# A change to a kernel

A Trainium2 kernel in raw Bass. Each change is traced through the code before it is run; then its result is given, and at the end why.

## The inputs

From the reference program:

~~~python
kernel_name = 'mk_cond_resid_d4_seqx_r8_0f8b9c'
~~~

The reference program's inputs, by name, type and shape:

~~~text
x: float32 [8, 128, 512]
itok_B_0_23: int32 [8]
itok_B_0_15: int32 [8]
itok_B_3_7: int32 [8]
itok_Bx16_0_63: int32 [8, 16]
itok_B_207_1644: int32 [8]
L0_cond_W: float32 [512, 512]
L0_cond_b: float32 [512]
L0_cond_lora_As: float32 [32, 512, 16]
L0_cond_lora_Bs: float32 [32, 16, 512]
L1_cond_weight: float32 [16, 512, 512]
L2_cond_A: float32 [8, 512, 16]
L2_cond_B: float32 [8, 16, 512]
L3_cond_Wq: float32 [4096, 512]
L3_cond_Wk: float32 [1024, 512]
L3_cond_Wv: float32 [1024, 512]
L3_cond_Wo: float32 [512, 4096]
L3_cond_q_norm_w: float32 [128]
L3_cond_k_norm_w: float32 [128]
L3_cond_k_cache: float32 [64, 32, 8, 128]
L3_cond_v_cache: float32 [64, 32, 8, 128]
~~~

## The kernel

This version passes the check below. Parts that the changes do not touch are left out, as marked.

~~~python
from contextlib import ExitStack
import numpy as np
import concourse.bass as bass
from concourse import mybir
ALU = mybir.AluOpType
ACT = mybir.ActivationFunctionType
F32 = mybir.dt.float32
F32R = mybir.dt.float32r
I32 = mybir.dt.int32
P = 128
B = 8
HID = 512
KT = HID // P
RANK = 16
SLOTS0, SLOTS1, SLOTS2 = 32, 16, 8
HQ, HK, D = 32, 8, 128
GROUP = HQ // HK
PAGES, PSIZE, NPP = 64, 32, 16
CACHE = NPP * PSIZE
CCH = CACHE // P
CH = CCH + 1
KEYS = CACHE + P
ROWS_PER_PAGE = PSIZE // CCH
UNITS = HK * B
WQKV = GROUP * D + 2 * D
WCOLS = KT * WQKV + GROUP * HID
WCH = WCOLS // B
AHEAD = B + 1
THETA = 10000.0
EPS = 1e-06
SCALE = 1.0 / float(np.sqrt(D))
LORA_SCALE = 2.0
NEG = -1e30
TWO_PI = 2.0 * np.pi
TURN_A = 6.28125
TURN_B = float(np.float32(np.round((TWO_PI - TURN_A) * 2.0**21) / 2.0**21))
TURN_C = float(TWO_PI - TURN_A - TURN_B)
ROUND_MAGIC = 1.5 * 2.0**23
PI_BELOW = float(np.nextafter(np.float32(np.pi), np.float32(0.0)))
def build(nc, x, x_t, ids0, ids1, ids2, table, lens, w0_t, bias0, lora_a, lora_b, w1_t, w2_b, w2_a,
          w_qkvo, q_norm, k_norm, k_rows, v_rows, inv_freq, row_in_table, ident_in, out):
    ctx = ExitStack()
    with ctx:
        def sem(name):
            return ctx.enter_context(nc.semaphore(name))
        def sb(name, shape, dt=F32, scope=ctx):
            return scope.enter_context(nc.sbuf_tensor(name, shape, dt))
        def pb(name, shape, scope=ctx):
            return scope.enter_context(nc.psum_tensor(name, shape, F32))
# ... lines 50 to 55 left out
        cos_k = sb("cos_k", [P, B, D])
        sin_k = sb("sin_k", [P, B, D])
# ... lines 58 to 66 left out
        xt_dram = nc.dram_tensor("xt_split", [B, P, 2, HID], F32).ap()
# ... lines 68 to 72 left out
        def w_home(chunk):
            return ((chunk >> 3) & 1) * WCOLS + (chunk & 7) * WCH
        w_hi_flat = w_hi[:, :, :].rearrange("p s c -> p (s c)")
        w_lo_flat = w_lo[:, :, :].rearrange("p s c -> p (s c)")
        def weight_high(copy, chunk, raw):
            return copy(w_hi_flat[:, bass.ds(w_home(chunk), WCH)], raw)
        def weight_low(chunk, raw):
            hi = w_hi_flat[:, bass.ds(w_home(chunk), WCH)]
            lo = w_lo_flat[:, bass.ds(w_home(chunk), WCH)]
            return nc.gpsimd.tensor_tensor(lo, raw, hi.bitcast(F32), ALU.subtract)
        with ExitStack() as p1:
            def slot(s):
                return s % 2
            def turns_of_slot(i, s):
                return i + s // 2 + 1
# ... lines 88 to 92 left out
            xbt = sb("xbt", [P, 2, HID], scope=p1)
# ... lines 94 to 115 left out
            wk_row = sb("wk_row", [P, D], scope=p1)
            wq_signed = sb("wq_signed", [P, D], scope=p1)
            wk_signed = sb("wk_signed", [P, D], scope=p1)
            row_f = sb("row_f", [P, B], scope=p1)
            sin_t = sb("sin_t", [P, B, D // 2], scope=p1)
# ... lines 121 to 132 left out
            def psem(name):
                return ctx.enter_context(nc.semaphore(name))
# ... lines 135 to 137 left out
                [psem(f"{name}_{which}") for which in ("even", "odd")] for name in ("x_in", "xt_in", "ab0_in", "w1_in", "ab2_in"))
            ones_set = psem("ones_set")
            w0_hi_out, w0_lo_out = psem("w0_hi_out"), psem("w0_lo_out")
            xt_hi_out, xt_lo_out = psem("xt_hi_out"), psem("xt_lo_out")
            base_done, h0_done, h0_out, l0_done, x1_out = (psem(s) for s in ("base_done", "h0_done", "h0_out", "l0_done", "x1_out"))
            t1_done, t1_out, l1_done, x2_out = (psem(s) for s in ("t1_done", "t1_out", "l1_done", "x2_out"))
            t2_done, t2_out, h2_done, h2_out = (psem(s) for s in ("t2_done", "t2_out", "h2_done", "h2_out"))
            l2_done, x3_out, y_out, t3_done = (psem(s) for s in ("l2_done", "x3_out", "y_out", "t3_done"))
            t3_hi, t3_lo, xt_stored = (psem(s) for s in ("t3_hi", "t3_lo", "xt_stored"))
            tab8_set, pool_step, arg_set, trig_done = (psem(s) for s in ("tab8_set", "pool_step", "arg_set", "trig_done"))
            w_first_in = [psem(f"w_first_in_{which}") for which in ("even", "odd")]
            def one(t, at):
                return t[bass.ds(at, 1)].rearrange("a p k r -> p (a k) r") if len(t.shape) == 4 else t[bass.ds(at, 1)].rearrange("a p c -> (a p) c")
        with ExitStack() as p2:
            kt_hi = sb("kt_hi", [P, KEYS], F32R, scope=p2)
            kt_lo = sb("kt_lo", [P, KEYS], F32R, scope=p2)
            v_hi = sb("v_hi", [P, CH, D], F32R, scope=p2)
            v_lo = sb("v_lo", [P, CH, D], F32R, scope=p2)
            qt_hi = sb("qt_hi", [P, GROUP * P], F32R, scope=p2)
            qt_lo = sb("qt_lo", [P, GROUP * P], F32R, scope=p2)
            prob = sb("prob", [P, GROUP, KEYS], scope=p2)
            pt_hi = sb("pt_hi", [P, CH, GROUP * P], F32R, scope=p2)
            pt_lo = sb("pt_lo", [P, CH, GROUP * P], F32R, scope=p2)
            ot_hi = sb("ot_hi", [P, GROUP * P], F32R, scope=p2)
            ot_lo = sb("ot_lo", [P, GROUP * P], F32R, scope=p2)
            rot_a = sb("rot_a", [P, GROUP + 1, D], scope=p2)
            rot_b = sb("rot_b", [P, GROUP + 1, D], scope=p2)
            rot = sb("rot", [P, GROUP + 1, D], scope=p2)
            key_sum = sb("key_sum", [P, D], scope=p2)
            mask = sb("mask", [P, KEYS], scope=p2)
            junk = sb("junk", [P, GROUP + 1, D], scope=p2)
            sq = sb("sq", [P, GROUP + 1], scope=p2)
            var = sb("var", [P, GROUP + 1], scope=p2)
            rstd = sb("rstd", [P, GROUP + 1], scope=p2)
            q_gain = sb("q_gain", [P, GROUP], scope=p2)
            low = sb("low", [P, GROUP], scope=p2)
            total = sb("total", [P, GROUP], scope=p2)
            inv = sb("inv", [P, GROUP], scope=p2)
            ps_s = pb("ps_s", [P, 3 * 512], p2)
            ps_ring = pb("ps_ring", [P, 2, 512], p2)
            ps_q = pb("ps_q", [P, 512], p2)
            ps_kv = pb("ps_kv", [P, 512], p2)
            ps_o = pb("ps_o", [P, 512], p2)
            def psem(name):
                return ctx.enter_context(nc.semaphore(name))
# ... lines 183 to 193 left out
            pv_done, ot_hi_out, ot_lo_out = psem("pv_done"), psem("ot_hi_out"), psem("ot_lo_out")
            out_proj, y_added, out_in = psem("out_proj"), psem("y_added"), psem("out_in")
            MIDDLE = KEYS - (512 - P)
            CUTS = ((KEYS - MIDDLE, KEYS), (0, KEYS - MIDDLE)), ((0, MIDDLE), (MIDDLE, KEYS))
            def score_slot(h):
                return P + (h % 2) * KEYS
            with nc.Block() as block:
                @block.sync
                def _(sp):
                    def first_input(i, s, first=False, start=False):
                        e, at = 2 * i + s, slot(s)
                        if not first:
                            sp.wait_ge(l0_done, e - 1)
                            sp.nop(nofuse=True)
                        if not start:
                            sp.dma_start(xbt[:, at, :], one(x_t, e)).then_inc(xt_in[at], 16)
                        id0 = sp.value_load(ids[0:1, 0, bass.ds(e, 1)], min_val=0, max_val=SLOTS0 - 1)
                        sp.dma_start(a0[:, at, :, :], one(lora_a, id0)).then_inc(ab0_in[at], 16)
                        sp.dma_start(b0[0:RANK, at, :], one(lora_b, id0)).then_inc(ab0_in[at], 16)
                        if not first:
                            sp.wait_ge(x1_out, e - 1)
                            sp.nop(nofuse=True)
                        sp.dma_start(xb[:, at, :], one(x, e)).then_inc(x_in[at], 16)
                    def second_weights(i, s, first=False):
                        e, at = 2 * i + s, slot(s)
# ... lines 219 to 221 left out
                        id1 = sp.value_load(ids[0:1, 1, bass.ds(e, 1)], min_val=0, max_val=SLOTS1 - 1)
                        sp.dma_start(w1[:, at, :, :], one(w1_t, id1)).then_inc(w1_in[at], 16)
                    def third_adapter(i, s, first=False):
                        e, at = 2 * i + s, slot(s)
                        if not first:
                            sp.wait_ge(l2_done, e - 1)
                            sp.nop(nofuse=True)
                        id2 = sp.value_load(ids[0:1, 2, bass.ds(e, 1)], min_val=0, max_val=SLOTS2 - 1)
                        sp.dma_start(b2[:, at, :, :], one(w2_b, id2)).then_inc(ab2_in[at], 16)
                        sp.dma_start(a2[:, at, :], one(w2_a, id2)).then_inc(ab2_in[at], 16)
                    sp.dma_start(xbt[:, 0, :], one(x_t, 0)).then_inc(xt_in[0], 16)
                    for k in range(KT):
                        sp.dma_start(w0_raw[:, k, :], w0_t[:, k, :]).then_inc(w0_in[k], 16)
                    sp.wait_ge(ids_in, 16)
                    first_input(0, 0, first=True, start=True)
                    for at in (0, 1):
                        sp.dma_start(b0[RANK:RANK + 1, at, :], bias0).then_inc(bias_in, 16)
                    sp.dma_start(ids[:, 1, :], ids1).then_inc(other_ids_in, 16)
                    sp.dma_start(ids[:, 2, :], ids2).then_inc(other_ids_in, 16)
                    sp.dma_start(ident[:, :], ident_in).then_inc(ident_in_place, 16)
                    sp.wait_ge(other_ids_in, 32)
                    second_weights(0, 0, first=True)
                    first_input(0, 1, first=True)
                    def layers(i, s, input_next=True, weights_next=True, first=False, start=False):
                        if input_next:
                            first_input(i, s + 2)
                        if weights_next:
                            second_weights(i, s + 1, first=start)
                        third_adapter(i, s, first=first)
# ... lines 251 to 259 left out
                    def step(n, weights, last, finished):
                        if not last:
                            sp.wait_ge(kv_proj, n + 1)
                            sp.nop(nofuse=True)
                            sp.dma_start(x_s[:, :, :].bitcast(F32), xt_dram[bass.ds((n + 1) & 7, 1), :, :, :].rearrange("a p s c -> p (a s) c")).then_inc(x_s_in, 16)
                        if weights:
                            sp.wait_ge(w_split, n + AHEAD)
                            sp.dma_start(w_raw[:, 0, :], w_qkvo[bass.ds(n + AHEAD, 1), :, :].rearrange("a p c -> p (a c)")).then_inc(w_raw_in, 16)
                        if finished:
                            sp.wait_ge(y_added, n)
                            sp.nop(nofuse=True)
                            sp.dma_start(out[bass.ds((n - 1) & 7, 1), :, :].rearrange("a p c -> p (a c)"),
                                         y[:, bass.ds((n - 1) & 7, 1), :].rearrange("p a c -> p (a c)")).then_inc(out_in, 16)
# ... lines 273 to 283 left out
                def _(pool):
                    steps = [0]
                    def step(ins):
                        steps[0] += 1
                        ins.then_inc(pool_step, 1)
                        pool.wait_ge(pool_step, steps[0])
                    nc.gpsimd.iota(pos[:, :], [[1, CCH], [CCH, P]], base=0, channel_multiplier=0,
                                   allow_small_or_imprecise_dtypes=True)
# ... lines 292 to 296 left out
                    pool.dma_start(wq_row[:, :], q_norm.partition_broadcast(P)).then_inc(tables_in, 16)
                    pool.dma_start(wk_row[:, :], k_norm.partition_broadcast(P)).then_inc(tables_in, 16)
                    step(nc.gpsimd.iota(row_f[:, :], [[0, B]], base=0, channel_multiplier=1,
                                        allow_small_or_imprecise_dtypes=True))
# ... lines 301 to 326 left out
                    def load_chunk(j, at):
                        pool.dma_start(w_raw[:, at, :], one(w_qkvo, 2 * j + at)).then_inc(w_first_in[at], 16)
# ... lines 329 to 348 left out
                    def gather(row, raw, rows, arrived):
                        pool.nop(nofuse=True)
                        nc.gpsimd.indirect_dma_start(
                            raw[:, :], None, rows, bass.IndirectOffsetOnAxis(row[:, 0:1], axis=0)).then_inc(arrived, 16)
# ... lines 353 to 358 left out
                    def next_keys(u):
                        pool.wait_ge(kc_turned, u)
                        next_rows(u)
                        gather(row_s, k_raw, k_rows, k_in)
                    def sum_queries(u, first=False):
                        pool.wait_ge(q_rotated, u + 1)
                        if not first:
                            pool.wait_ge(rot_turned, u)
                        nc.gpsimd.tensor_tensor(rot[:, 0:GROUP, :], rot_a[:, 0:GROUP, :], rot_b[:, 0:GROUP, :], ALU.add).then_inc(q_summed, 1)
                    def norm_factors(u):
                        pool.wait_ge(var_done, u + 1)
                        nc.gpsimd.tensor_tensor(rstd[:, :], var[:, :], neg_half[:, :], ALU.pow).then_inc(rstd_done, 1)
                    def step(n, weights, last, first=False):
                        vl = v_lo[:, 0:CCH, :].rearrange("p c d -> p (c d)")
                        vh = v_hi[:, 0:CCH, :].rearrange("p c d -> p (c d)")
                        pool.wait_ge(v_hi_out, n + 1)
                        nc.gpsimd.tensor_tensor(vl, v_raw[:, :], vh.bitcast(F32), ALU.subtract).then_inc(v_split, 1)
                        if not last:
                            pool.wait_ge(v_split, n + 1)
                            gather(row_s, v_raw, v_rows, v_in)
                        if weights:
                            pool.wait_ge(w_rounded, n + AHEAD + 1)
                            weight_low(n + AHEAD, w_raw[:, 0, :]).then_inc(w_split, 1)
                        if not last:
                            sum_queries(n + 1)
                            norm_factors(n + 1)
# ... lines 385 to 396 left out
                def _(act):
                    def copy(dst, src):
                        return nc.scalar.activation(dst, src, ACT.Copy)
                    act.dma_start(ids[:, 0, :], ids0).then_inc(ids_in, 16)
                    def input_high(i, s, first=False):
                        act.wait_ge(xt_in[slot(s)], 16 * turns_of_slot(i, s))
                        if not first:
                            act.wait_ge(base_done, 2 * i + s)
                        copy(xbt_hi[:, :], xbt[:, slot(s), :]).then_inc(xt_hi_out, 1)
                    def lora_high(e, first=False):
                        act.wait_ge(h0_done, e + 1)
                        if not first:
                            act.wait_ge(l0_done, e)
                        nc.scalar.activation(h0[0:RANK, :], ps_h0[0:RANK, 0:P], ACT.Copy, scale=LORA_SCALE).then_inc(h0_out, 1)
# ... lines 411 to 415 left out
                    def second_turned(e, first=False):
                        act.wait_ge(t2_done, e + 1)
                        if not first:
                            act.wait_ge(h2_done, e)
                        copy(x2t[:, :], ps_t2[:, :]).then_inc(t2_out, 1)
                    def second_low_rank(e, first=False):
                        act.wait_ge(h2_done, e + 1)
                        if not first:
                            act.wait_ge(l2_done, e)
                        copy(h2[:, :], ps_h2[0:RANK, 0:P]).then_inc(h2_out, 1)
                    def third_turned(e, first=False):
                        act.wait_ge(t3_done, e + 1)
                        if not first:
                            act.wait_ge(xt_stored, 16 * e)
                        copy(x3t[:, 0, :], ps_t3[:, :]).then_inc(t3_hi, 1)
                    def store(e):
                        act.wait_ge(t3_lo, e + 1)
                        act.dma_start(one(xt_dram, e), x3t[:, :, :].bitcast(F32)).then_inc(xt_stored, 16)
                    def layers(i, s, t2=True, t1=True, stored=True, h0_next=True, input_next=True, first=False, second=False):
                        t = 2 * i + s
                        if t2:
                            second_turned(t - 1, first=second)
                        if t1:
                            first_turned(t, first=first)
                        if stored:
                            store(t - 2)
                        if t2:
                            second_low_rank(t - 1, first=second)
                        if h0_next:
                            lora_high(t + 1)
                        if input_next:
                            input_high(i, s + 2)
                        if t2:
                            third_turned(t - 1, first=second)
# ... lines 450 to 457 left out
                    with act.Fori(1, B // 2 - 1) as i:
                        layers(i, 0)
                        layers(i, 1)
                    act.wait_ge(arg_set, 1)
                    nc.scalar.activation(sin_t[:, :, :], sin_arg, ACT.Sin)
                    nc.scalar.activation(cos_t[:, :, :], cos_arg, ACT.Sin).then_inc(trig_done, 1)
                    layers(B // 2 - 1, 0, input_next=False)
                    layers(B // 2 - 1, 1, h0_next=False, input_next=False)
                    nc.scalar.activation(exp_warm[:, :], ident[:, 0:1], ACT.Exp)
                    def copy(dst, src):
                        return nc.scalar.activation(dst, src, ACT.Copy)
                    def square(src, h):
                        nc.scalar.activation(junk[:, h, :], src, ACT.Square, accum_out=sq[:, h:h + 1]).then_inc(sq_done, 1)
                    def query_squares(u, heads, first=False):
                        act.wait_ge(q_rotated, u + 1)
                        if not first:
                            act.wait_ge(var_done, u)
                        for h in heads:
                            square(ps_q[:, h * D:(h + 1) * D], h)
                    def key_squares(u):
                        act.wait_ge(kv_proj, u + 1)
                        square(ps_kv[:, 0:D], GROUP)
                    def scale_key(u):
                        act.wait_ge(key_summed, u + 1)
                        act.wait_ge(rstd_done, u + 1)
                        nc.scalar.activation(rot[:, GROUP, :], key_sum[:, :], ACT.Copy, scale=rstd[:, GROUP:GROUP + 1]).then_inc(key_scaled, 1)
                    def cached_high(u, first=False):
                        act.wait_ge(kc_turned, u + 1)
                        if not first:
                            act.wait_ge(scores, GROUP * u)
                        copy(kt_hi[:, 0:CACHE], ps_ring[:, 0, :]).then_inc(kc_hi_out, 1)
                    def rotated_high(u):
                        act.wait_ge(rot_turned, u + 1)
                        copy(qt_hi[:, :], ps_q[:, :])
                        copy(kt_hi[:, CACHE:KEYS], ps_kv[:, 2 * D:3 * D]).then_inc(qt_hi_out, 1)
                    def out_high(u):
                        act.wait_ge(pv_done, u + 1)
                        copy(ot_hi[:, :], ps_o[:, :]).then_inc(ot_hi_out, 1)
                    def exps(n, h):
                        act.wait_ge(low_done, GROUP * n + h + 1)
                        nc.scalar.activation(prob[:, h, :], prob[:, h, :], ACT.Exp, bias=low[:, h:h + 1], scale=-1.0,
                                             accum_out=total[:, h:h + 1]).then_inc(exp_done, 1)
                    def normalize(n, h):
                        act.wait_ge(inv_done, GROUP * n + h + 1)
                        nc.scalar.activation(prob[:, h, :], prob[:, h, :], ACT.Copy, scale=inv[:, h:h + 1]).then_inc(prob_done, 1)
                    def chunk_high(n, c, bank):
                        act.wait_ge(p_turned, CH * n + c + 1)
                        copy(pt_hi[:, c, :], ps_ring[:, bank, :]).then_inc(pt_hi_out, 1)
                    def step(n, last, first=False):
                        if not first:
                            out_high(n - 1)
                        exps(n, 0)
                        exps(n, 1)
                        act.wait_ge(kv_proj, n + 1)
                        copy(v_hi[:, CCH, :], ps_kv[:, D:2 * D]).then_inc(vn_hi_out, 1)
                        normalize(n, 0)
                        normalize(n, 1)
                        if not last:
                            cached_high(n + 1)
                        exps(n, 2)
                        exps(n, 3)
                        normalize(n, 2)
                        normalize(n, 3)
                        if not last:
                            query_squares(n + 1, (0, 1))
                        chunk_high(n, 0, 1)
                        chunk_high(n, 1, 0)
                        if not last:
                            query_squares(n + 1, (2, 3))
                            key_squares(n + 1)
                        chunk_high(n, 2, 1)
                        if not last:
                            scale_key(n + 1)
                        chunk_high(n, 3, 0)
                        chunk_high(n, 4, 1)
                        if not last:
                            rotated_high(n + 1)
                    second_turned(B - 1)
                    store(B - 2)
                    second_low_rank(B - 1)
                    query_squares(0, range(GROUP), first=True)
                    key_squares(0)
                    third_turned(B - 1)
                    store(B - 1)
                    scale_key(0)
                    cached_high(0, first=True)
                    rotated_high(0)
                    step(0, False, first=True)
                    with act.Fori(1, UNITS - 1) as n:
                        step(n, False)
                    step(UNITS - 1, True)
                    out_high(UNITS - 1)
                @block.tensor
                def _(pe):
                    def turn(dst, src, done):
                        for k in range(KT):
                            mm = nc.tensor.transpose(dst[:, k * P:(k + 1) * P], src[:, k * P:(k + 1) * P], ident[:, :])
                        mm.then_inc(done, 1)
# ... lines 556 to 575 left out
                    def lora_out(e, at):
                        pe.wait_ge(h0_out, e + 1)
                        nc.tensor.matmul(ps_l0[:, :], h0[:, :], b0[:, at, :], start=False, stop=True).then_inc(l0_done, 1)
# ... lines 579 to 586 left out
                    def layer_2_in(i, s):
                        at = slot(s)
                        pe.wait_ge(t2_out, 2 * i + s + 1)
                        pe.wait_ge(ab2_in[at], 32 * turns_of_slot(i, s))
                        for k in range(KT):
                            mm = nc.tensor.matmul(ps_h2[0:RANK, 0:P], b2[:, at, k, :], x2t[:, k * P:(k + 1) * P],
                                                  start=(k == 0), stop=(k == KT - 1))
                        mm.then_inc(h2_done, 1)
                    def layer_2_out(e, at):
                        pe.wait_ge(h2_out, e + 1)
                        nc.tensor.matmul(ps_l2[:, :], h2[:, :], a2[:, at, :], start=True, stop=True).then_inc(l2_done, 1)
                    def layers(i, s, l0=True, l1=True, l2=True, second=False):
                        t = 2 * i + s
                        if l2:
                            pe.wait_ge(x2_out, t)
                            turn(ps_t2, x2[:, slot(s - 1), :], t2_done)
                        if l1:
                            pe.wait_ge(x1_out, t + 1)
                            turn(ps_t1, x1[:, slot(s), :], t1_done)
                        if l0:
                            base(t + 1)
                        if l2:
                            layer_2_in(i, s - 1)
                        if l0:
                            lora_in(i, s + 1)
                        if l1:
                            layer_1(i, s)
                        if l2:
                            layer_2_out(t - 1, slot(s - 1))
                        if l0:
                            lora_out(t + 1, slot(s + 1))
                        if l2:
                            pe.wait_ge(x3_out, t)
                            if not second:
                                pe.wait_ge(t3_lo, t - 1)
                            turn(ps_t3, x3, t3_done)
# ... lines 623 to 635 left out
                    def weight_rows(unit, at, size):
                        home = ((unit >> 3) & 1) * WCOLS + at
                        return w_hi_flat[:, bass.ds(home, size)], w_lo_flat[:, bass.ds(home, size)]
# ... lines 639 to 643 left out
                    def project_queries(u, first=False):
                        pe.wait_ge(x_s_in, 16 * (u + 1))
                        if not first:
                            pe.wait_ge(w_split, ((u >> 3) << 3) + B)
                            pe.wait_ge(qt_lo_out, u)
                        project(ps_q[:, :], u, 0, GROUP * D, (0, 1))
                    def project_queries_rest(u):
                        project(ps_q[:, :], u, 0, GROUP * D, (2, 3)).then_inc(q_proj, 1)
                    def project_new_key(u, first=False):
                        if not first:
                            pe.wait_ge(vn_lo_out, u)
                        project(ps_kv[:, 0:2 * D], u, GROUP * D, 2 * D, (0,))
                    def project_new_key_rest(u):
                        project(ps_kv[:, 0:2 * D], u, GROUP * D, 2 * D, (1, 2, 3)).then_inc(kv_proj, 1)
                    def turn_cached(u):
                        pe.wait_ge(k_in, 16 * (u + 1))
                        for c in range(CCH):
                            mm = nc.tensor.transpose(ps_ring[:, 0, c * P:(c + 1) * P], k_raw[:, c * D:(c + 1) * D], ident[:, :])
                        mm.then_inc(kc_turned, 1)
                    def turn_rotated(u):
                        pe.wait_ge(q_summed, u + 1)
                        pe.wait_ge(key_scaled, u + 1)
                        for h in range(GROUP):
                            nc.tensor.transpose(ps_q[:, h * P:(h + 1) * P], rot[:, h, :], ident[:, :])
                        nc.tensor.transpose(ps_kv[:, 2 * D:3 * D], rot[:, GROUP, :], ident[:, :]).then_inc(rot_turned, 1)
                    def score_pair(n, pair):
                        pe.wait_ge(low_done, GROUP * n + 2 * pair)
# ... lines 671 to 692 left out
                    def values(n, c):
                        pe.wait_ge(pt_lo_out, CH * n + c + 1)
                        mm = three(ps_o[:, :], (v_hi[:, c, :], v_lo[:, c, :]), (pt_hi[:, c, :], pt_lo[:, c, :]),
                                   c == 0, c == CH - 1)
                        if c == CH - 1:
                            mm.then_inc(pv_done, 1)
                    def step(n, last, first=False):
                        pe.wait_ge(qt_lo_out, n + 1)
                        pe.wait_ge(kc_lo_out, n + 1)
                        score_pair(n, 0)
                        if not last:
                            project_queries(n + 1)
                            turn_cached(n + 1)
                        score_pair(n, 1)
                        if not last:
                            project_queries_rest(n + 1)
                        if not first:
                            put_out(n - 1)
                        if not last:
                            project_new_key(n + 1)
                        turn_probs(n, 0, 1)
                        pe.wait_ge(kc_lo_out, n + 1 if last else n + 2)
                        turn_probs(n, 1, 0)
                        if not last:
                            project_new_key_rest(n + 1)
                        pe.wait_ge(v_split, n + 1)
                        pe.wait_ge(vn_lo_out, n + 1)
                        if not first:
                            pe.wait_ge(y_added, n)
                        pe.wait_ge(pt_lo_out, CH * n + 1)
                        turn_probs(n, 2, 1)
                        values(n, 0)
                        pe.wait_ge(pt_lo_out, CH * n + 2)
                        turn_probs(n, 3, 0)
                        values(n, 1)
                        pe.wait_ge(pt_lo_out, CH * n + 3)
                        turn_probs(n, 4, 1)
                        if not last:
                            turn_rotated(n + 1)
                        values(n, 2)
                        values(n, 3)
                        values(n, 4)
                    pe.wait_ge(w_split, B)
                    pe.wait_ge(x2_out, B)
                    turn(ps_t2, x2[:, slot(B - 1), :], t2_done)
                    project_queries(0, first=True)
                    layer_2_in(B // 2 - 1, 1)
                    project_queries_rest(0)
                    layer_2_out(B - 1, slot(B - 1))
                    project_new_key(0, first=True)
                    project_new_key_rest(0)
                    pe.wait_ge(x3_out, B)
                    pe.wait_ge(t3_lo, B - 1)
                    turn(ps_t3, x3, t3_done)
                    turn_cached(0)
                    turn_rotated(0)
                    step(0, False, first=True)
                    with pe.Fori(1, UNITS - 1) as n:
                        step(n, False)
                    step(UNITS - 1, True)
                    put_out(UNITS - 1)
                @block.vector
                def _(dve):
                    def rest(dst, src, high):
                        return nc.vector.tensor_tensor(dst, src, high.bitcast(F32), ALU.subtract)
                    def input_low(i, s):
                        dve.wait_ge(xt_hi_out, 2 * i + s + 1)
                        rest(xbt_lo[:, :], xbt[:, slot(s), :], xbt_hi[:, :]).then_inc(xt_lo_out, 1)
                    def third_turned(e):
                        dve.wait_ge(t3_hi, e + 1)
                        rest(x3t[:, 1, :], ps_t3[:, :], x3t[:, 0, :]).then_inc(t3_lo, 1)
                    def first_sum(i, s):
                        dve.wait_ge(l0_done, 2 * i + s + 1)
                        dve.wait_ge(x_in[slot(s)], 16 * turns_of_slot(i, s))
                        nc.vector.tensor_tensor(x1[:, slot(s), :], ps_l0[:, :], xb[:, slot(s), :], ALU.add).then_inc(x1_out, 1)
                    def second_sum(e, at):
                        dve.wait_ge(l1_done, e + 1)
                        nc.vector.tensor_tensor(x2[:, at, :], ps_l1[:, :], x1[:, at, :], ALU.add).then_inc(x2_out, 1)
                    def third_sum(e, at, first=False):
                        dve.wait_ge(l2_done, e + 1)
                        if not first:
                            dve.wait_ge(y_out, e)
                        nc.vector.tensor_tensor(x3[:, :], ps_l2[:, :], x2[:, at, :], ALU.add).then_inc(x3_out, 1)
                    def keep_sum(e):
                        dve.wait_ge(x3_out, e + 1)
                        nc.vector.tensor_copy(y[:, bass.ds(e, 1), :].rearrange("p a c -> p (a c)"), x3[:, :]).then_inc(y_out, 1)
                    def rotary_tables(w, signed, cs, sn):
                        half = D // 2
                        def wide(w, cut):
                            return w[:, cut].rearrange("p (b d) -> p b d", b=1).broadcast_to([P, B, half])
                        for here, there in ((slice(0, half), slice(half, D)), (slice(half, D), slice(0, half))):
                            nc.vector.tensor_tensor(cs[:, :, here], cos_t[:, :, :], wide(w, here), ALU.mult)
                            nc.vector.tensor_tensor(sn[:, :, here], sin_t[:, :, :], wide(signed, there), ALU.mult)
                    def layers(i, s, l0=True, l1=True, l2=True, input_next=True, second=False):
                        t = 2 * i + s
                        if input_next:
                            input_low(i, s + 2)
                        if l1:
                            second_sum(t, slot(s))
                        if l2:
                            dve.wait_ge(x2_out, t)
                            third_sum(t - 1, slot(s - 1), first=second)
                        if l0:
                            dve.wait_ge(x2_out, t)
                            first_sum(i, s + 1)
                        if l2:
                            keep_sum(t - 1)
                        if l2:
                            third_turned(t - 1)
                    nc.vector.memset(h0[:, :], 1.0).then_inc(ones_set, 1)
                    input_low(0, 0)
                    for k in range(KT):
                        dve.wait_ge(w0_hi_out, k + 1)
                        rest(w0_lo[:, k, :], w0_raw[:, k, :], w0_hi[:, k, :]).then_inc(w0_lo_out, 1)
                    input_low(0, 1)
                    first_sum(0, 0)
                    dve.wait_ge(tables_in, 16 * 6)
                    nc.vector.tensor_scalar(tab8[:, :], tab_i[:, :], float(ROWS_PER_PAGE), None, ALU.mult).then_inc(tab8_set, 1)
                    dve.wait_ge(tab8_set, 1)
                    nc.vector.tensor_tensor(
                        row_id[:, :].rearrange("p (g b) -> p g b", g=HK), part_row[:, :].rearrange("p (g b) -> p g b", g=HK),
                        tab8[:, :].rearrange("p (g b) -> p g b", g=1).broadcast_to([P, HK, B]), ALU.add).then_inc(row_id_set, 1)
                    layers(0, 0, l2=False)
                    layers(0, 1, second=True)
                    with dve.Fori(1, B // 2 - 1) as i:
                        layers(i, 0)
                        layers(i, 1)
                    layers(B // 2 - 1, 0, input_next=False)
                    dve.wait_ge(trig_done, 1)
                    rotary_tables(wq_row, wq_signed, cos_q, sin_q)
                    layers(B // 2 - 1, 1, l0=False, input_next=False)
                    rotary_tables(wk_row, wk_signed, cos_k, sin_k)
                    def rest(dst, src, high):
                        return nc.vector.tensor_tensor(dst, src, high.bitcast(F32), ALU.subtract)
                    def set_mask(u):
                        nc.vector.tensor_scalar(mask[:, 0:CACHE], pos[:, :], len_f[:, bass.ds(u & 7, 1)], NEG,
                                                ALU.is_ge, ALU.mult).then_inc(mask_set, 1)
                    def swap(src, heads):
                        return src.rearrange("p (h s d) -> p h s d", h=heads, s=2)
                    def halves(u, table, heads):
                        for o in (0, D // 2):
                            yield slice(o, o + D // 2), slice(D // 2 - o, D - o), table[:, bass.ds(u & 7, 1), o:o + D // 2].broadcast_to([P, heads, D // 2])
                    def rotate_queries(u, first=False):
                        dve.wait_ge(q_proj, u + 1)
                        if not first:
                            dve.wait_ge(q_summed, u)
                        q = ps_q[:, :].rearrange("p (h d) -> p h d", h=GROUP)
                        nc.vector.tensor_tensor(rot_a[:, 0:GROUP, :], q, cos_q[:, bass.ds(u & 7, 1), :].broadcast_to([P, GROUP, D]), ALU.mult)
                    def rotate_queries_rest(u):
                        q = ps_q[:, :].rearrange("p (h d) -> p h d", h=GROUP)
                        for here, there, sines in halves(u, sin_q, GROUP):
                            ins = nc.vector.tensor_tensor(rot_b[:, 0:GROUP, here], q[:, :, there], sines, ALU.mult)
                        ins.then_inc(q_rotated, 1)
                    def variances(u, first=False):
                        dve.wait_ge(sq_done, (GROUP + 1) * (u + 1))
                        if not first:
                            dve.wait_ge(rstd_done, u)
                        nc.vector.tensor_scalar(var[:, :], sq[:, :], 1.0 / D, EPS, ALU.mult, ALU.add).then_inc(var_done, 1)
                    def rotate_key(u, first=False):
                        if not first:
                            dve.wait_ge(key_scaled, u)
                        key = ps_kv[:, 0:D].rearrange("p (h d) -> p h d", h=1)
                        nc.vector.tensor_tensor(rot_a[:, GROUP:, :], key, cos_k[:, bass.ds(u & 7, 1), :], ALU.mult)
                        for here, there, sines in halves(u, sin_k, 1):
                            ins = nc.vector.tensor_tensor(rot_b[:, GROUP:, here], key[:, :, there], sines, ALU.mult)
                        ins.then_inc(key_rotated, 1)
                        dve.wait_ge(key_rotated, u + 1)
                        nc.vector.tensor_tensor(key_sum[:, :], rot_a[:, GROUP, :], rot_b[:, GROUP, :], ALU.add).then_inc(key_summed, 1)
                    def gains(u, first=False):
                        dve.wait_ge(rstd_done, u + 1)
                        nc.vector.tensor_scalar(q_gain[:, :], rstd[:, 0:GROUP], -SCALE, None, ALU.mult).then_inc(gain_done, 1)
                    def values_high(n, first=False):
                        dve.wait_ge(v_in, 16 * (n + 1))
                        if not first:
                            dve.wait_ge(pv_done, n)
                        nc.vector.tensor_copy(v_hi[:, 0:CCH, :].rearrange("p c d -> p (c d)"), v_raw[:, :]).then_inc(v_hi_out, 1)
                    def weights_high(n):
                        dve.wait_ge(w_raw_in, 16 * (n + 1))
                        weight_high(nc.vector.tensor_copy, n + AHEAD, w_raw[:, 0, :]).then_inc(w_rounded, 1)
                    def cached_low(u):
                        dve.wait_ge(kc_hi_out, u + 1)
                        rest(kt_lo[:, 0:CACHE], ps_ring[:, 0, :], kt_hi[:, 0:CACHE]).then_inc(kc_lo_out, 1)
                    def rotated_low(u):
                        dve.wait_ge(qt_hi_out, u + 1)
                        rest(qt_lo[:, :], ps_q[:, :], qt_hi[:, :])
                        rest(kt_lo[:, CACHE:KEYS], ps_kv[:, 2 * D:3 * D], kt_hi[:, CACHE:KEYS]).then_inc(qt_lo_out, 1)
                    def out_low(u):
                        dve.wait_ge(ot_hi_out, u + 1)
                        rest(ot_lo[:, :], ps_o[:, :], ot_hi[:, :]).then_inc(ot_lo_out, 1)
# ... lines 882 to 887 left out
                    def inverse(n, h):
                        dve.wait_ge(exp_done, GROUP * n + h + 1)
                        nc.vector.reciprocal(inv[:, h:h + 1], total[:, h:h + 1]).then_inc(inv_done, 1)
                    def add_out(u):
                        dve.wait_ge(out_proj, u + 1)
                        yb = y[:, bass.ds(u & 7, 1), :].rearrange("p a c -> p (a c)")
                        nc.vector.tensor_tensor(yb, ps_o[:, :], yb, ALU.add).then_inc(y_added, 1)
                    def chunk_low(n, c, bank):
                        dve.wait_ge(pt_hi_out, CH * n + c + 1)
                        rest(pt_lo[:, c, :], ps_ring[:, bank, :], pt_hi[:, c, :]).then_inc(pt_lo_out, 1)
                    def step(n, weights, last, first=False):
                        if not first:
                            out_low(n - 1)
                        dve.wait_ge(mask_set, n + 1)
                        dve.wait_ge(gain_done, n + 1)
                        if not first:
                            dve.wait_ge(p_turned, CH * n)
                        lowest(n, 0)
                        lowest(n, 1)
                        inverse(n, 0)
                        values_high(n, first)
                        inverse(n, 1)
                        dve.wait_ge(vn_hi_out, n + 1)
                        rest(v_lo[:, CCH, :], ps_kv[:, D:2 * D], v_hi[:, CCH, :]).then_inc(vn_lo_out, 1)
                        if weights:
                            weights_high(n)
                        lowest(n, 2)
                        lowest(n, 3)
                        if not last:
                            cached_low(n + 1)
                        inverse(n, 2)
                        if not last:
                            rotate_queries(n + 1)
                        inverse(n, 3)
                        if not last:
                            rotate_queries_rest(n + 1)
                        if not first:
                            add_out(n - 1)
                        if not last:
                            dve.wait_ge(low_done, GROUP * (n + 1))
                            set_mask(n + 1)
                        chunk_low(n, 0, 1)
                        chunk_low(n, 1, 0)
                        if not last:
                            variances(n + 1)
                            rotate_key(n + 1)
                        chunk_low(n, 2, 1)
                        chunk_low(n, 3, 0)
                        chunk_low(n, 4, 1)
                        if not last:
                            gains(n + 1)
                            rotated_low(n + 1)
                    dve.wait_ge(x2_out, B)
                    third_sum(B - 1, slot(B - 1))
                    rotate_queries(0, first=True)
                    rotate_queries_rest(0)
                    keep_sum(B - 1)
                    variances(0, first=True)
                    rotate_key(0, first=True)
                    third_turned(B - 1)
                    nc.vector.memset(mask[:, CACHE:], 0.0)
                    set_mask(0)
                    gains(0)
                    cached_low(0)
                    rotated_low(0)
                    step(0, True, False, first=True)
                    with dve.Fori(1, UNITS - AHEAD) as n:
                        step(n, True, False)
                    with dve.Fori(UNITS - AHEAD, UNITS - 1) as n:
                        step(n, False, False)
                    step(UNITS - 1, False, True)
                    out_low(UNITS - 1)
                    add_out(UNITS - 1)
def kernel(x, itok_B_0_23, itok_B_0_15, itok_B_3_7, itok_Bx16_0_63, itok_B_207_1644, L0_cond_W, L0_cond_b,
# ... lines 962 to 965 left out
    def tiles(a):
        a = np.asarray(a)
        a = a.reshape(*a.shape[:-2], KT, P, a.shape[-1])
        return np.moveaxis(a, -3, -2)
    def swap(a):
        return np.swapaxes(np.asarray(a), -1, -2)
# ... lines 972 to 977 left out
    def cache_rows(a):
        a = np.asarray(a).reshape(PAGES, ROWS_PER_PAGE, CCH, HK, D)
        return a.transpose(3, 0, 1, 2, 4).reshape(HK * PAGES * ROWS_PER_PAGE, CCH * D)
# ... lines 981 to 986 left out
        "x_t": tiles(swap(x)).reshape(B, P, HID),
# ... lines 988 to 1010 left out
    for name, a in arrays.items():
        a = np.ascontiguousarray(a)
        sent[f"{name}_dram"] = a
        args.append(nc.dram_tensor(f"{name}_dram", a.shape, mybir.dt.from_np(a.dtype), kind="ExternalInput").ap())
    args.append(nc.dram_tensor("out_dram", (B, P, HID), F32, kind="ExternalOutput").ap())
# ... lines 1016 to 1019 left out
~~~

## The check

Each version is built for the chip and then run in the instruction-level simulator with its race detector on. The run must end, and the outputs must be finite and agree with the reference within bounds. A version can fail by a data race, a semaphore race, a deadlock, NaN or inf, wrong values, a read of memory that it has not written, or a refusal by the build. The simulator fills memory that was never written with NaN and refuses most reads of bytes that still belong to an earlier tile. The race detector takes semaphore waits and drains, with what follows from them, as order. Queue order serves between TensorE's matmuls and transposes, except in the row-tile case below; on another engine it does not order a compute instruction's write after an earlier compute instruction's read, whatever the distance. It also counts as data races, when nothing orders them, two engines on one PSUM bank and 32-partition quadrant, reads included; two matmuls from different row tiles of one tiling mode into one bank and quadrant; and two Pool instructions in which different Q7 cores both read or both write the same 16 partitions, the cores being counted from each operand's start partition. A wait on an engine's compute instruction covers its earlier compute instructions. Most reads of SBUF or PSUM bytes last written under another tensor's name are refused, padding included.

## Change 1, to the kernel above

~~~diff
--- before.py
+++ after.py
@@ -149,27 +149,27 @@
             def one(t, at):
                 return t[bass.ds(at, 1)].rearrange("a p k r -> p (a k) r") if len(t.shape) == 4 else t[bass.ds(at, 1)].rearrange("a p c -> (a p) c")
         with ExitStack() as p2:
+            rot_a = sb("rot_a", [P, GROUP + 1, D], scope=p2)
+            rot_b = sb("rot_b", [P, GROUP + 1, D], scope=p2)
+            rot = sb("rot", [P, GROUP + 1, D], scope=p2)
+            key_sum = sb("key_sum", [P, D], scope=p2)
+            junk = sb("junk", [P, GROUP + 1, D], scope=p2)
+            sq = sb("sq", [P, GROUP + 1], scope=p2)
+            var = sb("var", [P, GROUP + 1], scope=p2)
+            rstd = sb("rstd", [P, GROUP + 1], scope=p2)
+            q_gain = sb("q_gain", [P, GROUP], scope=p2)
             kt_hi = sb("kt_hi", [P, KEYS], F32R, scope=p2)
             kt_lo = sb("kt_lo", [P, KEYS], F32R, scope=p2)
+            qt_hi = sb("qt_hi", [P, GROUP * P], F32R, scope=p2)
+            qt_lo = sb("qt_lo", [P, GROUP * P], F32R, scope=p2)
             v_hi = sb("v_hi", [P, CH, D], F32R, scope=p2)
             v_lo = sb("v_lo", [P, CH, D], F32R, scope=p2)
-            qt_hi = sb("qt_hi", [P, GROUP * P], F32R, scope=p2)
-            qt_lo = sb("qt_lo", [P, GROUP * P], F32R, scope=p2)
             prob = sb("prob", [P, GROUP, KEYS], scope=p2)
             pt_hi = sb("pt_hi", [P, CH, GROUP * P], F32R, scope=p2)
             pt_lo = sb("pt_lo", [P, CH, GROUP * P], F32R, scope=p2)
             ot_hi = sb("ot_hi", [P, GROUP * P], F32R, scope=p2)
             ot_lo = sb("ot_lo", [P, GROUP * P], F32R, scope=p2)
-            rot_a = sb("rot_a", [P, GROUP + 1, D], scope=p2)
-            rot_b = sb("rot_b", [P, GROUP + 1, D], scope=p2)
-            rot = sb("rot", [P, GROUP + 1, D], scope=p2)
-            key_sum = sb("key_sum", [P, D], scope=p2)
             mask = sb("mask", [P, KEYS], scope=p2)
-            junk = sb("junk", [P, GROUP + 1, D], scope=p2)
-            sq = sb("sq", [P, GROUP + 1], scope=p2)
-            var = sb("var", [P, GROUP + 1], scope=p2)
-            rstd = sb("rstd", [P, GROUP + 1], scope=p2)
-            q_gain = sb("q_gain", [P, GROUP], scope=p2)
             low = sb("low", [P, GROUP], scope=p2)
             total = sb("total", [P, GROUP], scope=p2)
             inv = sb("inv", [P, GROUP], scope=p2)
@@ -200,12 +200,12 @@
             with nc.Block() as block:
                 @block.sync
                 def _(sp):
-                    def first_input(i, s, first=False, start=False):
+                    def first_input(i, s, first=False):
                         e, at = 2 * i + s, slot(s)
                         if not first:
                             sp.wait_ge(l0_done, e - 1)
                             sp.nop(nofuse=True)
-                        if not start:
+                        if not first:
                             sp.dma_start(xbt[:, at, :], one(x_t, e)).then_inc(xt_in[at], 16)
                         id0 = sp.value_load(ids[0:1, 0, bass.ds(e, 1)], min_val=0, max_val=SLOTS0 - 1)
                         sp.dma_start(a0[:, at, :, :], one(lora_a, id0)).then_inc(ab0_in[at], 16)
@@ -232,8 +232,9 @@
                     sp.dma_start(xbt[:, 0, :], one(x_t, 0)).then_inc(xt_in[0], 16)
                     for k in range(KT):
                         sp.dma_start(w0_raw[:, k, :], w0_t[:, k, :]).then_inc(w0_in[k], 16)
+                    sp.dma_start(xbt[:, 1, :], one(x_t, 1)).then_inc(xt_in[1], 16)
                     sp.wait_ge(ids_in, 16)
-                    first_input(0, 0, first=True, start=True)
+                    first_input(0, 0, first=True)
                     for at in (0, 1):
                         sp.dma_start(b0[RANK:RANK + 1, at, :], bias0).then_inc(bias_in, 16)
                     sp.dma_start(ids[:, 1, :], ids1).then_inc(other_ids_in, 16)
@@ -532,16 +533,16 @@
                         chunk_high(n, 4, 1)
                         if not last:
                             rotated_high(n + 1)
+                    store(B - 2)
                     second_turned(B - 1)
-                    store(B - 2)
-                    second_low_rank(B - 1)
                     query_squares(0, range(GROUP), first=True)
                     key_squares(0)
+                    second_low_rank(B - 1)
+                    cached_high(0, first=True)
+                    scale_key(0)
+                    rotated_high(0)
                     third_turned(B - 1)
                     store(B - 1)
-                    scale_key(0)
-                    cached_high(0, first=True)
-                    rotated_high(0)
                     step(0, False, first=True)
                     with act.Fori(1, UNITS - 1) as n:
                         step(n, False)
@@ -733,19 +734,19 @@
                         values(n, 3)
                         values(n, 4)
                     pe.wait_ge(w_split, B)
+                    project_queries(0, first=True)
+                    project_queries_rest(0)
+                    project_new_key(0, first=True)
+                    project_new_key_rest(0)
                     pe.wait_ge(x2_out, B)
                     turn(ps_t2, x2[:, slot(B - 1), :], t2_done)
-                    project_queries(0, first=True)
+                    turn_cached(0)
                     layer_2_in(B // 2 - 1, 1)
-                    project_queries_rest(0)
                     layer_2_out(B - 1, slot(B - 1))
-                    project_new_key(0, first=True)
-                    project_new_key_rest(0)
+                    turn_rotated(0)
                     pe.wait_ge(x3_out, B)
                     pe.wait_ge(t3_lo, B - 1)
                     turn(ps_t3, x3, t3_done)
-                    turn_cached(0)
-                    turn_rotated(0)
                     step(0, False, first=True)
                     with pe.Fori(1, UNITS - 1) as n:
                         step(n, False)
@@ -804,8 +805,8 @@
                     for k in range(KT):
                         dve.wait_ge(w0_hi_out, k + 1)
                         rest(w0_lo[:, k, :], w0_raw[:, k, :], w0_hi[:, k, :]).then_inc(w0_lo_out, 1)
+                    first_sum(0, 0)
                     input_low(0, 1)
-                    first_sum(0, 0)
                     dve.wait_ge(tables_in, 16 * 6)
                     nc.vector.tensor_scalar(tab8[:, :], tab_i[:, :], float(ROWS_PER_PAGE), None, ALU.mult).then_inc(tab8_set, 1)
                     dve.wait_ge(tab8_set, 1)
@@ -821,7 +822,6 @@
                     dve.wait_ge(trig_done, 1)
                     rotary_tables(wq_row, wq_signed, cos_q, sin_q)
                     layers(B // 2 - 1, 1, l0=False, input_next=False)
-                    rotary_tables(wk_row, wk_signed, cos_k, sin_k)
                     def rest(dst, src, high):
                         return nc.vector.tensor_tensor(dst, src, high.bitcast(F32), ALU.subtract)
                     def set_mask(u):
@@ -937,19 +937,20 @@
                         if not last:
                             gains(n + 1)
                             rotated_low(n + 1)
+                    rotate_queries(0, first=True)
+                    rotate_queries_rest(0)
+                    rotary_tables(wk_row, wk_signed, cos_k, sin_k)
+                    variances(0, first=True)
+                    rotate_key(0, first=True)
                     dve.wait_ge(x2_out, B)
                     third_sum(B - 1, slot(B - 1))
-                    rotate_queries(0, first=True)
-                    rotate_queries_rest(0)
+                    gains(0)
+                    cached_low(0)
+                    rotated_low(0)
                     keep_sum(B - 1)
-                    variances(0, first=True)
-                    rotate_key(0, first=True)
                     third_turned(B - 1)
                     nc.vector.memset(mask[:, CACHE:], 0.0)
                     set_mask(0)
-                    gains(0)
-                    cached_low(0)
-                    rotated_low(0)
                     step(0, True, False, first=True)
                     with dve.Fori(1, UNITS - AHEAD) as n:
                         step(n, True, False)
~~~

### Trace

1. The hunks in order.
 - p2 SBUF list: `rot_a`, `rot_b`, `rot`, `key_sum`, `junk`, `sq`, `var`, `rstd`, `q_gain` move to the front; `qt_hi`/`qt_lo` precede `v_hi`/`v_lo`.
 - SP `first_input`: `start` goes.
 - SP prologue: the `xbt` slot 1 load is issued early on `xt_in[1]`.
 - ACT tail: `store(B - 2)`, squares, `cached_high(0)`, `scale_key(0)` and `rotated_high(0)` move earlier.
 - PE tail: projections into `ps_q`/`ps_kv` precede the `x2_out` wait; `turn_cached` and `turn_rotated` move up.
 - DVE prologue: `first_sum(0, 0)` precedes `input_low(0, 1)`.
 - DVE: k `rotary_tables` (`cos_k`, `sin_k`) moves after `rotate_queries_rest(0)`.
 - DVE tail: key work precedes `third_sum`.

2. SBUF list. No size changes. The front group holds four 2560-byte tensors, `key_sum` at 512 and small ones, about 10.8 KB; `kt_*` and `qt_*` take it to about 20 KB. Do these cover p1 bytes still read, such as `wk_row` or `sin_t`? Those are declared after `xbt` and many other p1 tensors. The first p1 declarations are left out, so the overlap cannot be computed.

3. SP. Only `first_input(0, 0)` and `first_input(0, 1)` have `first=True`. Slot 0 and slot 1 of `xbt` are each loaded once before the loop, leaving `xt_in[0]` and `xt_in[1]` at 16, as `turns_of_slot(0, 0)` = `turns_of_slot(0, 1)` = 1 asks. Later calls load as before. Counts agree.

4. DVE prologue. Can `first_sum(0, 0)` block on `input_low(0, 1)`? It needs `l0_done` 1, from element 0, and `x_in[0]` 16. The printed `layers` does `turn(ps_t1, …)` of element 0 before `base(t + 1)`, so element 1's low half is not evidently needed. The PE prologue itself is left out; no cycle is visible.

5. Tail deadlock, by hand. PE gives `q_proj` 1 and `kv_proj` 1, then waits `x2_out` 8, supplied by `second_sum(7)` in the last `layers`. DVE gives `q_rotated` 1; ACT, after `t2_out` 8, gives `sq_done` 5; DVE gives `var_done` 1 and `key_summed` 1. ACT `second_low_rank(7)` frees `layer_2_out`, hence `third_sum`. `key_scaled` 1 frees `turn_rotated(0)`, `rot_turned` 1 frees `rotated_high`, then `t3_done` 8 and `t3_hi` 8 follow. `third_turned(7)` needs `xt_stored` 112, given through `store(6)`, now first. No cycle in the printed lines.

6. PSUM. `turn_cached(0)` now writes `ps_ring[:, 0, :]` before `layer_2_in`, and `ps_q` is written without the `x2_out` 8 wait. Which p1 tensors hold those banks is left out. This place stays open.

7. `cos_q`. Does losing `dve.wait_ge(x2_out, B)` before `rotate_queries(0)` leave it unordered? q tables are written before `layers(B // 2 - 1, 1, …)`. There `third_sum(6)` follows them and raises `x3_out` to 7; `keep_sum(6)` waits for 7 on DVE. That wait covers the earlier table writes.

8. `cos_k` and `sin_k`. The new order is `rotate_queries_rest(0)`, four table writes, `variances(0)`, `rotate_key(0)`. The first reader is `nc.vector.tensor_tensor(rot_a[:, GROUP:, :], key, cos_k[…], ALU.mult)`. Which wait after the tables covers them? The table instructions carry no `then_inc`. `variances` waits `sq_done` 5: ACT reached it through `act.wait_ge(q_rotated, u + 1)` and `kv_proj`. `q_rotated` 1 is raised by `rotate_queries_rest`, now before the tables. `first=True` skips the others, and the `key_rotated` wait comes after the reads.

9. Before the change the tables preceded `q_rotated`, so `sq_done` covered them through ACT. Now nothing does. The Trainium skill's VectorE page says DRAIN does not make a same-engine read-after-write safe and that a semaphore is needed; it also measured one intervening DVE op as removing the stale read. Here `variances` intervenes, plus the last `sin_k` write for `cos_k`. On silicon values may come out right, yet the detector's order comes from waits and drains, and DVE queue order is not listed as sufficient. Whether distance excuses this read is not stated.

10. Weighing. The unordered `cos_k`/`sin_k` read-after-write is present on every schedule; the hidden bank map adds risk of the same class. Deadlock and count errors look unlikely. The forecast is a data race, first at `rotate_key(0)` reading `cos_k`.

Verdict before the run: it fails with a data race (chance of passing: 27 in 100).

### Result

The version failed with a data race.

~~~text
RaceCondition: Single-core race (core 0)
READ(cos_k) without proper synchronization with prior op WRITE(cos_k) which is DVE instruction #60, but this READ is only synchronized with DVE instructions through #59.
Prior Instruction I-2191 : DVE TensorTensor out=[dt.float32@cos_k_set:[[1024, 128], [128, 8], [1, 64]]] in=[dt.float32@cos_t_set:[[512, 128], [1, 512]], dt.float32@wk_row_set:[[128, 128], [0, 8], [1, 64]]] op=AluOpType.mult 
Current Instruction I-2197 : DVE TensorTensor out=[dt.float32@rot_a_set+512:[[640, 128], [1, 128]]] in=[dt.float32@ps_kv_set:[[512, 128], [1, 128]], dt.float32@cos_k_set:[[1024, 128], [1, 128]]] op=AluOpType.mult 
~~~

## Trying a fix

Steps 8 and 9 found it: the message's WRITE(cos_k), DVE #60, is the first moved table write, and I-2197 is `rotate_key(0)`; order reaches only #59. A completion increment on the last `sin_k` write, awaited before `rotate_key(0)`, covers all four writes and keeps the move.

~~~diff
--- before.py
+++ after.py
@@ -193,4 +193,5 @@
             p_turned, pt_hi_out, pt_lo_out = psem("p_turned"), psem("pt_hi_out"), psem("pt_lo_out")
             pv_done, ot_hi_out, ot_lo_out = psem("pv_done"), psem("ot_hi_out"), psem("ot_lo_out")
+            key_tables_set = psem("key_tables_set")
             out_proj, y_added, out_in = psem("out_proj"), psem("y_added"), psem("out_in")
             MIDDLE = KEYS - (512 - P)
@@ -784,5 +785,6 @@
                         for here, there in ((slice(0, half), slice(half, D)), (slice(half, D), slice(0, half))):
                             nc.vector.tensor_tensor(cs[:, :, here], cos_t[:, :, :], wide(w, here), ALU.mult)
-                            nc.vector.tensor_tensor(sn[:, :, here], sin_t[:, :, :], wide(signed, there), ALU.mult)
+                            ins = nc.vector.tensor_tensor(sn[:, :, here], sin_t[:, :, :], wide(signed, there), ALU.mult)
+                        return ins
                     def layers(i, s, l0=True, l1=True, l2=True, input_next=True, second=False):
                         t = 2 * i + s
@@ -940,6 +942,7 @@
                     rotate_queries(0, first=True)
                     rotate_queries_rest(0)
-                    rotary_tables(wk_row, wk_signed, cos_k, sin_k)
+                    rotary_tables(wk_row, wk_signed, cos_k, sin_k).then_inc(key_tables_set, 1)
                     variances(0, first=True)
+                    dve.wait_ge(key_tables_set, 1)
                     rotate_key(0, first=True)
                     dve.wait_ge(x2_out, B)
~~~

The new semaphore rises once, on the fourth table write, and its wait needs only an earlier DVE instruction, so it closes the `cos_k` and `sin_k` reads without a cycle. It takes one more semaphore, which likely fits. The larger risk is a fault hidden behind this one: the early `cached_high(0)` and `turn_cached(0)` write SBUF and PSUM whose first-phase owners are in left-out lines. The run reached `rotate_key(0)` without such a report, which favours passing. Chance of passing: 82 in 100.

The patched version passed the check.

The pass confirms that the increment on the last `sin_k` write and its wait before `rotate_key(0)` close the race; the patched version was not run on a chip. This cures the fault by real order and keeps the moves of the change, at the price of one semaphore. The first call, for `cos_q` and `sin_q`, needs no mending: `keep_sum(6)` waits for `x3_out` 7, raised after those writes. The forecast's doubt about early `cached_high(0)` and `turn_cached(0)` rested on left-out lines.

## Why change 1 failed

The rule comes from the check's output: queue order on VectorE did not cover a read of what an earlier VectorE instruction wrote. The Trainium skill's VectorE page likewise says that the DRAIN does not make such a pair safe.

Before the change the tables preceded `rotate_queries(0)`, so `q_rotated`, and through it `sq_done`, covered them. Harm on a chip is not settled: the same page measured one intervening DVE op removing the stale read, and here at least two intervene.

The trace in hindsight. The trace reached the real cause; steps 8 and 9 decided it, and they hold.

Recounts agree: `xt_stored` 112 is 16 × 7, and the front SBUF group is 10,828 bytes.

Step 3's "each loaded once before the loop" is likely too few. The left-out lines hide SP's loop, but the `first` and `start` options of its `layers` point to calls for `i` = 0 ahead of the loop, and these load elements 2 and 3 into the same slots. The value 16 is then only what the first wait on each slot asks for. The change leaves those later loads alone, so the step's conclusion that the counts agree is not affected.

Step 9's doubt, "Whether distance excuses this read is not stated", is settled for the checker: the intervening instructions excused nothing.

Steps 2 and 6 met left-out lines (the p1 SBUF and PSUM layout), as did steps 4 and 5 in part (the PE prologue and Pool's first unit). The patched version keeps all those moves and passes, so the simulator accepts them; step 10's "hidden bank map" risk did not appear there.

To carry over. When table writes without an increment move past the instruction whose semaphore used to cover them, follow each wait on that engine between the writes and the read back to the exact instruction it covers. If every such instruction precedes the writes, a later read on the same engine needs a wait that covers them, or a drain between the writes and the read.
